# A change to a kernel

A Trainium2 kernel in raw Bass. Each change is traced through the code before it is run; then its result is given, and at the end why.

## The inputs

From the reference program:

~~~python
kernel_name = 'mk_seq_postln_d1_jaxref_r4_68da40'
~~~

The reference program's inputs, by name, type and shape:

~~~text
L0_attn_x: float32 [8, 2048, 256]
L0_attn_q_w: float32 [256, 256]
L0_attn_q_b: float32 [256]
L0_attn_k_w: float32 [256, 256]
L0_attn_k_b: float32 [256]
L0_attn_v_w: float32 [256, 256]
L0_attn_v_b: float32 [256]
L0_attn_conv_w: float32 [256, 1, 3]
L0_attn_conv_b: float32 [256]
L0_attn_out_w: float32 [256, 256]
L0_attn_out_b: float32 [256]
L0_ffn_ln_gamma: float32 [256]
L0_ffn_ln_beta: float32 [256]
L0_ffn_fc1_q: int32 [256, 1024]
L0_ffn_fc1_scales: float32 [2, 1024]
L0_ffn_fc1_bias: float32 [1024]
L0_ffn_fc2_q: int32 [1024, 256]
L0_ffn_fc2_scales: float32 [8, 256]
L0_ffn_fc2_bias: float32 [256]
~~~

## The kernel

This version passes the check below. Parts that the changes do not touch are left out, as marked.

~~~python
from contextlib import ExitStack
import concourse.bass as bass
from concourse import mybir
F32 = mybir.dt.float32
F32R = mybir.dt.float32r
I32 = mybir.dt.int32
ALU = mybir.AluOpType
ACT = mybir.ActivationFunctionType
AX = mybir.AxisListType
P = 128
B, N, C = 8, 2048, 256
H, D = 16, 16
NK = N // 2
F = 1024
QB = 512
NB = B * N // QB
BPB = N // QB
CC = C // P
FC = F // P
TT = QB // P
KB = QB // 2
KT = NK // P
G = 4
HG = H // G
KROWS = 3 * D
HALF = P // 2
VC = 2 * D
DEN = NB * H // P
STEPS = G * KT
LEAD = 12
EPS = 1e-5
QB_C, KB_C, VB_C, CB_C, GA_C, BE_C, CW_C, B1_C = 0, 2, 4, 6, 8, 10, 12, 18
NCOLS = B1_C + FC
OB_R, B2_R, S1_R, S2_R = 0, C, 2 * C, 2 * C + CC * F
NROWS = S2_R + FC * C
def build_layer(nc, x, wq_t, wk_t, wv_t, wo_t, w1_q, w2_q, cols, rows, out):
    x_blk = x.rearrange("(n t p) c -> n p t c", t=TT, p=P)
    out_blk = out.rearrange("(n t p) c -> n p t c", t=TT, p=P)
    scratch = lambda name, shape: nc.dram_tensor(name, shape, F32, kind="Internal").ap()
# ... lines 40 to 46 left out
    with ExitStack() as whole:
        keep = lambda name, shape, dt=F32: whole.enter_context(nc.sbuf_tensor(name, shape, dt))
        col = keep("col", [P, NCOLS])
        ident = keep("ident", [P, P])
# ... lines 51 to 58 left out
        with ExitStack() as until_finish:
            room = lambda name, shape, dt=F32: until_finish.enter_context(nc.sbuf_tensor(name, shape, dt))
# ... lines 61 to 64 left out
            q_loaded = [until_finish.enter_context(nc.semaphore(f"q_loaded{g}")) for g in range(G)]
            kv_loaded = [until_finish.enter_context(nc.semaphore(f"kv_loaded{g}")) for g in range(G)]
# ... lines 67 to 70 left out
def stage(nc):
    ctx = ExitStack()
    sb = lambda name, shape, dt=F32: ctx.enter_context(nc.sbuf_tensor(name, shape, dt))
    ps = lambda name, shape: ctx.enter_context(nc.psum_tensor(name, shape, F32))
    sem = lambda name: ctx.enter_context(nc.semaphore(name))
    return ctx, sb, ps, sem
def load_q(sp, e, n, g):
    for h in range(2):
        for r, src in enumerate((e["q_hi_d"], e["q_hi_d"], e["q_lo_d"])):
            heads = src[n][g * HG * D:(g + 1) * HG * D, :].rearrange("(a h d) t -> h d a t", h=2, d=D)
            at = h * HALF + r * D
            sp.dma_start(e["q_s"][g][at:at + D, :, :].bitcast(F32), heads[h]).then_inc(e["q_loaded"][g], 16)
def load_kv(sp, e, b, g):
    for h in range(2):
        for r, src in enumerate((e["k_hi_d"], e["k_lo_d"], e["k_hi_d"])):
            heads = src[b][g * HG * D:(g + 1) * HG * D, :].rearrange("(a h d) t -> h d a t", h=2, d=D)
            at = h * HALF + r * D
            sp.dma_start(e["k_s"][g][at:at + D, :, :].bitcast(F32), heads[h]).then_inc(e["kv_loaded"][g], 16)
    vs = e["v_d"][b].rearrange("(t p) c -> p t c", p=P)[:, :, g * HG * VC:(g + 1) * HG * VC]
    sp.dma_start(e["v_s"][g][:, :, :, :].rearrange("p t h c -> p t (h c)"), vs).then_inc(e["kv_loaded"][g], 16)
def setup(nc, e):
    col, ident, wo, b1, b1_half, ob, b2_half = (e[k] for k in ("col", "ident", "wo", "b1", "b1_half", "ob", "b2_half"))
    qb_scaled, minus_half = e["qb_scaled"], e["minus_half"]
    ctx, sb, ps, sem = stage(nc)
    with ctx:
# ... lines 96 to 108 left out
        FH = FC // 2
# ... lines 110 to 131 left out
        def _(pool):
            pool.memset(ones[:, :], 1.0).then_inc(consts, 1)
            pool.memset(half[:, :], 0.5).then_inc(consts, 1)
            pool.memset(minus_half[:, :], -0.5).then_inc(consts, 1)
            pool.memset(ident[:, :], 0.0).then_inc(masked, 1)
            pool.wait_ge(masked, 1)
            pool.affine_select(out=ident[:, :], in_=ident[:, :], compare_op=ALU.not_equal, fill=1.0, base=0,
                               pattern=[[-1, P]], channel_multiplier=1).then_inc(masked, 1)
            pool.wait_ge(masked, 2)
            for g in range(G):
                for h in range(2):
                    pool.memset(e["k_s"][g][h * HALF + 2 * D:(h + 1) * HALF, :, :].bitcast(F32), 1.0)\
                        .then_inc(masked, 1)
            pool.wait_ge(masked, 2 + 2 * G)
# ... lines 146 to 148 left out
        @block.scalar
        def _(act):
            act.wait_ge(w2_loaded, 3 * 16)
            for k in (0, FH):
                nc.scalar.activation(w2_s[:, k:k + FH, :], w2_s[:, k:k + FH, :], ACT.Copy, scale=0.25)\
                    .then_inc(scaled, 1)
        @block.tensor
        def _(pe):
            pe.wait_ge(consts, 3)
            pe.wait_ge(small_loaded, 2 * 16)
            pe.matmul(b2_ps[:, :], half[:, :], row[:, B2_R:B2_R + C], start=True, stop=True).then_inc(bias_up, 1)
            pe.wait_ge(w1_up, CC)
            for f in range(FC):
                for c in range(CC):
                    last = pe.matmul(b1_ps[:, f:f + 1], w1_f[:, c, f * P:(f + 1) * P], col[:, BE_C + c:BE_C + c + 1],
                                     start=c == 0, stop=c == CC - 1)
            last.then_inc(b1_done, 1)
            pe.wait_ge(vb_up, CC)
            pe.wait_ge(wo_loaded, 16)
            for c in range(CC):
                pe.matmul(ob_ps[:, :], vb_wide[:, c, :], wo[:, c, :], start=c == 0, stop=False)
            pe.matmul(ob_ps[:, :], ones[0:1, :], row[:, OB_R:OB_R + C], start=False, stop=True).then_inc(bias_up, 1)
        @block.vector
        def _(dve):
# ... lines 173 to 203 left out
def project(nc, e):
    x_blk, col, ident, wq, wk, wv, qb_scaled = (
        e[k] for k in ("x_blk", "col", "ident", "wq", "wk", "wv", "qb_scaled"))
    q_hi_d, q_lo_d, k_hi_d, k_lo_d, v_d = (e[k] for k in ("q_hi_d", "q_lo_d", "k_hi_d", "k_lo_d", "v_d"))
    ctx, sb, ps, sem = stage(nc)
    with ctx:
        two = range(2)
# ... lines 211 to 220 left out
        v_f = [sb(f"v_f{i}", [P, KB // P, H, VC]) for i in two]
        xt_ps = [ps(f"xt_ps{c}", [P, QB]) for c in range(CC)]
        q_ps = [ps(f"q_ps{c}", [P, QB]) for c in range(CC)]
        k_ps, v_ps = ps("k_ps", [P, CC, KB]), ps("v_ps", [P, KB // P, C])
        x_loaded = [sem(f"x_loaded{j}") for j in range(BPB)]
        stored = [sem(f"stored{i}") for i in two]
        turned, xt_up, edge_up, acc_up, conv_up = (sem(n) for n in ("turned", "xt_up", "edge_up", "acc_up", "conv_up"))
        q_mm, k_mm, v_mm = sem("q_mm"), sem("k_mm"), sem("v_mm")
        q_up, k_up, v_up = sem("q_up"), sem("k_up"), sem("v_up")
        hi_up, lo_up, ones_up = sem("hi_up"), sem("lo_up"), sem("ones_up")
        begun = sem("sp_begun1")
        ST = 5 * 16
        block = ctx.enter_context(nc.Block())
        def each_block(eng, start, end):
            with eng.Fori(0, B - 1) as b:
                for j in range(BPB):
                    start(b, j + 1)
                    end(b, j)
            for j in range(BPB):
                if j + 1 < BPB:
                    start(B - 1, j + 1)
                end(B - 1, j)
        @block.sync
        def _(sp):
            def load(b, j):
                sp.dma_start(x_in[j][:, :, :], x_blk[BPB * b + j]).then_inc(x_loaded[j], 16)
            def store(b, j):
# ... lines 248 to 254 left out
                sp.dma_start(by_row(q_lo_d[m]), q_lo[i][:, :, :].bitcast(F32)).then_inc(stored[i], 16)
                keys = slice(j * KB, (j + 1) * KB)
                sp.dma_start(by_row(k_hi_d[b])[:, :, keys], k_hi[i][:, :, :].bitcast(F32)).then_inc(stored[i], 16)
                sp.dma_start(by_row(k_lo_d[b])[:, :, keys], k_lo[i][:, :, :].bitcast(F32)).then_inc(stored[i], 16)
                sp.dma_start(by_row(v_d[b][keys, :]), v_f[i][:, :, :, :].rearrange("p t h c -> p t (h c)"))\
                    .then_inc(stored[i], 16)
            sp.sem_inc(begun, 1)
            for given in (edge_up, conv_up, k_up, *stored):
                sp.sem_inc(given, 1)
            sp.sem_inc(v_mm, 2)
            sp.sem_inc(q_mm, 1 + CC)
            sp.sem_inc(lo_up, 3)
            sp.sem_inc(v_up, 3)
            for j in range(BPB):
                load(0, j)
            with sp.Fori(0, B - 1) as b:
                for j in range(BPB):
                    sp.wait_ge(turned, CC * (BPB * b + j + 1))
                    sp.wait_ge(begun, 1)
                    load(b + 1, j)
# ... lines 275 to 284 left out
        def _(pe):
            def turn(b, j):
                m, i = BPB * b + j, j % 2
                pe.wait_ge(x_loaded[j % BPB], 16 * (b + j // BPB + 1))
                for c in range(CC):
                    pe.wait_ge(xt_up, CC * m + c + 1)
                    for t in range(TT):
                        last = pe.transpose(xt_ps[c][:, t * P:(t + 1) * P], x_in[j % BPB][:, t, c * P:(c + 1) * P],
                                            ident[:, :])
                    last.then_inc(turned, 1)
            def products(b, j):
                m, i = BPB * b + j, j % 2
                pe.wait_ge(xt_up, CC * m + 2 * CC)
                for h in range(CC):
                    pe.wait_ge(q_up, CC * m + h + 1)
                    for c in range(CC):
                        last = pe.matmul(q_ps[h][:, :], wq[:, c, h * P:(h + 1) * P], x_t[i][:, c, 1:QB + 1],
                                         start=c == 0, stop=c == CC - 1)
                    last.then_inc(q_mm, 1)
                pe.wait_ge(conv_up, 1 + CC * m + CC)
                pe.wait_ge(k_up, 1 + CC * m)
                for h in range(CC):
                    for c in range(CC):
                        last = pe.matmul(k_ps[:, h, :], wk[:, c, h * P:(h + 1) * P], conv[i][:, c, :],
                                         start=c == 0, stop=c == CC - 1)
                last.then_inc(k_mm, 1)
                pe.wait_ge(v_up, 3 + 2 * m)
                for t in range(KB // P):
                    for c in range(CC):
                        last = pe.matmul(v_ps[:, t, :], conv[i][:, c, t * P:(t + 1) * P], wv[:, c, :],
                                         start=c == 0, stop=c == CC - 1)
                last.then_inc(v_mm, 1)
            turn(0, 0)
            each_block(pe, turn, products)
        @block.scalar
        def _(act):
            def turned_out(b, j):
                m, i = BPB * b + j, j % 2
                act.wait_ge(q_mm, 1 + CC * m)
                act.wait_ge(edge_up, 1 + m)
                for c in range(CC):
                    act.wait_ge(turned, CC * m + c + 1)
                    nc.scalar.activation(x_t[i][:, c, 1:QB + 1], xt_ps[c][:, :], ACT.Copy).then_inc(xt_up, 1)
            def products_out(b, j):
                m, i = BPB * b + j, j % 2
                act.wait_ge(lo_up, 1 + 2 * m)
                for h in range(CC):
                    act.wait_ge(q_mm, 1 + CC * m + h + 1 + CC)
                    nc.scalar.activation(q_f[i][:, h, :], q_ps[h][:, :], ACT.Identity,
                                         bias=qb_scaled[:, h:h + 1], scale=float(D) ** -0.5).then_inc(q_up, 1)
                act.wait_ge(k_mm, m + 1)
                for h in range(CC):
                    nc.scalar.activation(k_f[i][:, h, :], k_ps[:, h, :], ACT.Identity,
                                         bias=col[:, KB_C + h:KB_C + h + 1]).then_inc(k_up, 1)
                act.wait_ge(stored[i], 1 + BPB * ST // 2 * b + ST * (j // 2))
                act.wait_ge(v_mm, 1 + m + 2)
                nc.scalar.activation(v_f[i][:, :, :, 0:D], v_ps[:, :, :].rearrange("p t (h d) -> p t h d", h=H),
                                     ACT.Copy).then_inc(v_up, 2)
            act.sem_inc(xt_up, CC)
            act.sem_inc(q_up, CC)
            act.wait_ge(ones_up, 2)
            turned_out(0, 0)
            each_block(act, turned_out, products_out)
        @block.vector
        def _(dve):
            def convolve(b, j):
                m, i = BPB * b + j, j % 2
                dve.wait_ge(conv_up, 1 + CC * m)
                if j % BPB == 0:
                    dve.memset(x_t[i][:, :, 0:1], 0.0).then_inc(edge_up, 1)
                else:
                    dve.tensor_copy(x_t[i][:, :, 0:1], x_t[1 - i][:, :, QB:QB + 1]).then_inc(edge_up, 1)
                dve.wait_ge(edge_up, 1 + m + 1)
# ... lines 358 to 360 left out
                for c in range(CC):
                    dve.tensor_scalar(acc[0][:, c, :], x_t[i][:, c, 0:QB:2], w(c, 0), col[:, CB_C + c:CB_C + c + 1],
                                      ALU.mult, ALU.add).then_inc(acc_up, 1)
                for c in range(CC):
                    dve.wait_ge(acc_up, 2 * CC * m + c + 1)
                    dve.scalar_tensor_tensor(out=acc[1][:, c, :], in0=x_t[i][:, c, 1:QB:2], scalar=w(c, 1),
                                             in1=acc[0][:, c, :], op0=ALU.mult, op1=ALU.add).then_inc(acc_up, 1)
                for c in range(CC):
                    dve.wait_ge(acc_up, 2 * CC * m + CC + c + 1)
                    dve.scalar_tensor_tensor(out=conv[i][:, c, :], in0=x_t[i][:, c, 2:QB + 1:2], scalar=w(c, 2),
                                             in1=acc[1][:, c, :], op0=ALU.mult, op1=ALU.add).then_inc(conv_up, 1)
            def upper_halves(b, j):
                m, i = BPB * b + j, j % 2
                dve.wait_ge(stored[i], 1 + BPB * ST // 2 * b + ST * (j // 2))
                dve.wait_ge(q_up, CC * m + 2 * CC)
                dve.tensor_copy(q_hi[i][:, :, :], q_f[i][:, :, :]).then_inc(hi_up, 1)
                dve.wait_ge(k_up, 1 + CC * m + CC)
                dve.tensor_copy(k_hi[i][:, :, :], k_f[i][:, :, :]).then_inc(hi_up, 1)
            convolve(0, 0)
            each_block(dve, convolve, upper_halves)
        @block.gpsimd
        def _(pool):
            for i in two:
                pool.memset(v_f[i][:, :, :, :], 1.0).then_inc(ones_up, 1)
            with pool.Fori(0, B) as b:
                for j in range(BPB):
                    m, i = BPB * b + j, j % 2
                    pool.wait_ge(stored[i], 1 + BPB * ST // 2 * b + ST * (j // 2))
                    pool.wait_ge(hi_up, 2 * m + 1)
                    pool.tensor_tensor(q_lo[i][:, :, :], q_f[i][:, :, :], q_hi[i][:, :, :].bitcast(F32),
                                       ALU.subtract).then_inc(lo_up, 1)
                    pool.wait_ge(hi_up, 2 * m + 2)
                    pool.tensor_tensor(k_lo[i][:, :, :], k_f[i][:, :, :], k_hi[i][:, :, :].bitcast(F32),
                                       ALU.subtract).then_inc(lo_up, 1)
def attention(nc, e):
    o_d, all_dens, all_rdens, ident, q_s, k_s, v_s, q_loaded, kv_loaded = (
        e[k] for k in ("o_d", "all_dens", "all_rdens", "ident", "q_s", "k_s", "v_s", "q_loaded", "kv_loaded"))
    ctx, sb, ps, sem = stage(nc)
    with ctx:
        two, groups = range(2), range(G)
        RING = 3
        probs = [sb(f"probs{i}", [P, HG, QB]) for i in two]
        half_max = [sb(f"half_max{i}", [P, TT * HG, 2]) for i in two]
        neg_max = [sb(f"neg_max{i}", [P, TT * HG]) for i in two]
        max_row = [sb(f"max_row{i}", [TT * HG, P], F32R) for i in two]
        o_sb = [sb(f"o_sb{i}", [P, QB]) for i in two]
        dens, rdens = [sb(f"dens{k}", [P, QB]) for k in range(DEN - 1)], [sb(f"rdens{k}", [P, QB]) for k in range(DEN - 1)]
        score_ps = [ps(f"score_ps{i}", [P, 2, QB]) for i in two]
        spare_ps = [ps(f"spare_ps{i}", [P, QB]) for i in range(RING)]
        pv_ps = ps("pv_ps", [P, QB])
        m_loaded = [sem(f"m_loaded{g}") for g in groups]
        o_stored = [sem(f"o_stored{i}") for i in two]
        first_mm, first_used, maxed, turned, row_up = (
            sem(n) for n in ("first_mm", "first_used", "maxed", "max_turned", "row_up"))
        scored, exped, pv_done, o_up = (sem(n) for n in ("scored", "exped", "pv_done", "o_up"))
        den_loaded, rden_up, rden_stored = sem("early_den_loaded"), sem("early_rden_up"), sem("early_rden_stored")
        begun = sem("sp_begun2")
        QL, KVL, ML, OS = 6 * 16, 7 * 16, 2 * 16, 16
        half_rows = range(2)
        TURN = (2 * KT - LEAD) % KT
        def bank(s, u):
            return spare_ps[(4 * s + u + (s - TURN - 1 + KT) // KT) % RING]
        assert (4 * STEPS + G) % RING == 0
        block = ctx.enter_context(nc.Block())
        @block.sync
        def _(sp):
            def load_max(n, g):
                sp.wait_ge(row_up, 1 + G * n + g + 1)
                sp.wait_ge(begun, 1)
                for h in half_rows:
                    at = h * HALF + KROWS
                    row = q_s[g][at:at + 1, :, :].rearrange("p a (t q) -> p (a t) q", t=TT)
                    sp.dma_start(row.bitcast(F32), max_row[g % 2][h * 2 * TT:(h + 1) * 2 * TT, :].bitcast(F32))\
                        .then_inc(m_loaded[g], 16)
            def one_block(n, refill, next_kv):
                for g in groups:
                    if g + 1 < G:
                        load_max(n, g + 1)
                    elif refill:
                        load_max(n + 1, 0)
                    if refill:
                        if next_kv is None:
                            sp.wait_ge(scored, 2 * (STEPS * n + KT * (g + 1)))
                        else:
                            sp.wait_ge(pv_done, STEPS * n + KT * (g + 1) + 2)
                            sp.wait_ge(begun, 1)
                            load_kv(sp, e, next_kv, g)
                            sp.wait_ge(kv_loaded[g], KVL * (next_kv + 1))
                        sp.wait_ge(begun, 1)
                        load_q(sp, e, n + 1, g)
                    sp.wait_ge(o_up, 1 + G * n + g + 1)
                    sp.wait_ge(begun, 1)
                    heads = o_d[n][g * HG:(g + 1) * HG, :, :].rearrange("h c t -> (h c) t")
                    sp.dma_start(heads, o_sb[g % 2][:, :]).then_inc(o_stored[g % 2], 16)
            sp.sem_inc(begun, 1)
            for given in (*o_stored, *m_loaded, o_up, row_up):
                sp.sem_inc(given, 1)
            for g in groups[1:]:
                load_kv(sp, e, 0, g)
                load_q(sp, e, 0, g)
            load_max(0, 0)
            with sp.Fori(0, B - 1) as b:
                for j in range(BPB):
                    one_block(BPB * b + j, True, b + 1 if j == BPB - 1 else None)
            for j in range(BPB - 1):
                one_block(BPB * (B - 1) + j, True, None)
            for i in two:
                sp.wait_ge(o_stored[i], 1 + OS * (DEN - 1) * P // H * G // 2)
            for k in range(DEN - 1):
                sp.dma_start(dens[k][:, :], all_dens[k]).then_inc(den_loaded, 16)
            one_block(NB - 1, False, None)
            sp.wait_ge(rden_up, DEN - 1)
            for k in range(DEN - 1):
                sp.dma_start(all_rdens[k], rdens[k][:, :]).then_inc(rden_stored, 16)
            sp.wait_ge(rden_stored, 16 * (DEN - 1))
            for i in two:
                sp.wait_ge(o_stored[i], 1 + OS * NB * G // 2)
        @block.tensor
        def _(pe):
            def first(n, part, keys):
                g, r = part // KT % G, part % KT
                n1 = n + part // STEPS
                if r == 0 and keys == 0:
                    pe.wait_ge(q_loaded[g], QL * (n1 + 1))
                    if isinstance(n1, int) and n1 == 0:
                        pe.wait_ge(kv_loaded[g], KVL)
                t, a, u = r // 2, r % 2, 2 * keys + 1
                s = part - LEAD
                behind_turn = s % KT == TURN + 1 and s > TURN - KT
                if behind_turn and keys == 1:
                    pe.wait_ge(row_up, 1 + G * n + (s - TURN - 1 + KT) // KT + 1)
                near = s % KT == TURN + 1 and keys == 0
                pe.wait_ge(first_used, 4 * (STEPS * n + part) + u + 1 + near)
                for h in half_rows:
                    at = slice(h * HALF, h * HALF + KROWS)
                    pe.matmul(bank(s, 2 * keys + h)[:, :], q_s[g][at, a, t * P:(t + 1) * P],
                              k_s[g][at, a, keys * 512:(keys + 1) * 512], start=True, stop=True)\
                        .then_inc(first_mm, 1)
            def turn_max(n, s, more):
                g = (s - TURN) // KT + 1
                pe.wait_ge(maxed, G * n + g + 1)
                pe.wait_ge(first_used, 4 * STEPS * n + (4 * (s + LEAD) + 2 if more else 4 * STEPS) + RING)
                pe.transpose(bank(s, 4)[0:TT * HG, 0:P], neg_max[g % 2][:, :], ident[:, :]).then_inc(turned, 1)
            def scores(n, s, a):
                n, s = (n + 1, 0) if s == STEPS else (n, s)
                g, t = s // KT, s % KT
                if t == 0 and a == 0:
                    pe.wait_ge(m_loaded[g], 1 + ML * (n + 1))
                pe.wait_ge(exped, 2 * (STEPS * n + s) + a + 1)
                for h in half_rows:
                    at = slice(h * HALF, h * HALF + KROWS + 1)
                    last = pe.matmul(score_ps[a][:, h, :], k_s[g][at, a, t * P:(t + 1) * P],
                                     q_s[g][at, a, :], start=True, stop=True)
                last.then_inc(scored, 1)
            def weigh(n, s):
                g, t = s // KT, s % KT
                if t == 0:
                    pe.wait_ge(o_up, 1 + G * n + g)
                pe.wait_ge(exped, 2 * (STEPS * n + s) + 4)
                for h in range(HG):
                    last = pe.matmul(pv_ps[h * VC:(h + 1) * VC, :], v_s[g][:, t, h, :], probs[s % 2][:, h, :],
                                     start=t == 0, stop=t == KT - 1)
                last.then_inc(pv_done, 1)
            def one_block(n, more):
                for s in range(STEPS):
                    ahead = more or s + LEAD < STEPS
                    follow = more or s + 1 < STEPS
                    for a in half_rows:
                        if ahead:
                            first(n, s + LEAD, a)
                        if follow:
                            scores(n, s + 1, a)
                    weigh(n, s)
                    if s % KT == TURN and (more or s + KT < STEPS):
                        turn_max(n, s, more or s + LEAD < STEPS)
            pe.sem_inc(first_used, RING)
            pe.sem_inc(exped, 2)
            for part in range(LEAD):
                for keys in half_rows:
                    first(0, part, keys)
                if part - LEAD == TURN - KT:
                    turn_max(0, part - LEAD, True)
            scores(0, 0, 0)
            scores(0, 0, 1)
            with pe.Fori(0, NB - 1) as n:
                one_block(n, True)
            one_block(NB - 1, False)
        @block.scalar
        def _(act):
            def exps(n, s):
                n, s = (n + 1, 0) if s == STEPS else (n, s)
                k = STEPS * n + s
                for a in range(2):
                    if a == 0:
                        act.wait_ge(pv_done, k + 1)
                    act.wait_ge(scored, 2 * k + a + 1)
                    nc.scalar.activation(probs[s % 2][:, 2 * a:2 * a + 2, :], score_ps[a][:, :, :], ACT.Exp)\
                        .then_inc(exped, 1)
            def one_block(n, more):
                for s in range(STEPS):
                    if more or s + 1 < STEPS:
                        exps(n, s + 1)
                    if s % KT == KT - 1:
                        g = s // KT
                        act.wait_ge(o_stored[g % 2], 1 + OS * 2 * n + OS * (g // 2))
                        act.wait_ge(pv_done, STEPS * n + s + 1 + 2)
                        nc.scalar.activation(o_sb[g % 2][:, :], pv_ps[:, :], ACT.Copy).then_inc(o_up, 1)
            act.sem_inc(pv_done, 2)
            exps(0, 0)
            with act.Fori(0, NB - 1) as n:
                one_block(n, True)
            one_block(NB - 1, False)
        @block.vector
        def _(dve):
            def maxima(n, part):
                g, r = part // KT % G, part % KT
                t, a = r // 2, r % 2
                for u in range(4):
                    h, keys = u % 2, u // 2
                    i = 4 * (STEPS * n + part) + u
                    dve.wait_ge(first_mm, i + 1)
                    c = (2 * h + a) * TT + t
                    dve.reduce_max(half_max[g % 2][:, c, keys:keys + 1], bank(part - LEAD, u)[:, :], AX.X)\
                        .then_inc(first_used, 1)
                if r == KT - 1:
                    dve.wait_ge(first_used, 4 * (STEPS * n + part + 1) + RING)
                    dve.tensor_reduce(neg_max[g % 2][:, :], half_max[g % 2][:, :, :], AX.X, ALU.max, negate=True)\
                        .then_inc(maxed, 1)
            def rows(n, s):
                g = (s - TURN) // KT + 1
                n, g = (n + 1, 0) if g == G else (n, g)
                slot, full = (g - 2, n + 1) if g >= 2 else (g + 2, n)
                dve.wait_ge(m_loaded[slot], 1 + ML * full)
                dve.wait_ge(turned, G * n + g + 1)
                dve.tensor_copy(max_row[g % 2][:, :], bank(s, 4)[0:TT * HG, 0:P]).then_inc(row_up, 1)
            def one_block(n, more):
                for s in range(STEPS):
                    if more or s + LEAD < STEPS:
                        maxima(n, s + LEAD)
                    if s % KT == TURN and (more or s + KT < STEPS):
                        rows(n, s)
            for part in range(LEAD):
                maxima(0, part)
                if part - LEAD == TURN - KT:
                    rows(0, part - LEAD)
            with dve.Fori(0, NB - 1) as n:
                one_block(n, True)
            one_block(NB - 1, False)
            dve.wait_ge(den_loaded, 16 * (DEN - 1))
            for k in range(DEN - 1):
                dve.reciprocal(rdens[k][:, :], dens[k][:, :]).then_inc(rden_up, 1)
def finish(nc, e):
    x_blk, out_blk, o_d, rden_d, all_dens, all_rdens, ident, wo = (
        e[k] for k in ("x_blk", "out_blk", "o_d", "rden_d", "all_dens", "all_rdens", "ident", "wo"))
    w1_hi, w1_lo, w2_hi, w2_lo, b1, b1_half, ob, b2_half, minus_half = (
        e[k] for k in ("w1_hi", "w1_lo", "w2_hi", "w2_lo", "b1", "b1_half", "ob", "b2_half", "minus_half"))
    ctx, sb, ps, sem = stage(nc)
    with ctx:
        two = range(2)
        RING = 4
        UNROLL = 4
        x_in = [sb(f"x_res{i}", [P, TT, C]) for i in two]
        num = [sb(f"num{i}", [P, CC, QB]) for i in two]
        rden = [sb(f"rden{i}", [P, CC, QB]) for i in two]
        r1, x1, hid, r3 = (sb(name, [P, TT, C]) for name in ("r1", "x1", "hid", "r3"))
        x1_b2 = [sb(f"x1_b2_{i}", [P, TT, C]) for i in range(UNROLL)]
        h_hi, h_lo = sb("h_hi", [P, CC, QB], F32R), sb("h_lo", [P, CC, QB], F32R)
        tanh, y = [sb(f"tanh{i}", [P, QB]) for i in two], [sb(f"y{i}", [P, QB]) for i in two]
        act_f = [sb(f"act_f{i}", [P, QB]) for i in range(RING)]
        a_hi = [sb(f"a_hi{i}", [P, FC, QB], F32R) for i in two]
        a_lo = [sb(f"a_lo{i}", [P, FC, QB], F32R) for i in two]
        y_out = [sb(f"y_out{i}", [P, TT, C]) for i in two]
        dens, rdens = sb("last_dens", [P, QB]), sb("last_rdens", [P, QB])
        stats = [sb(f"stats{i}", [P, TT, 6]) for i in range(3)]
        mv = [sb(f"mv{i}", [P, TT, 2]) for i in range(3)]
        var_e = [sb(f"var_e{i}", [P, TT]) for i in range(3)]
        rstd = [sb(f"rstd{i}", [P, TT]) for i in range(3)]
        proj_ps = [ps(f"proj_ps{i}", [P, 2, C]) for i in two]
        ht_ps = [ps(f"ht_ps{c}", [P, QB]) for c in range(CC)]
        fc1_ps = [ps(f"fc1_ps{i}", [P, QB]) for i in two]
        fc2_ps = [ps(f"fc2_ps{i}", [P, 2, C]) for i in two]
        den_loaded, rden_stored = sem("den_loaded"), sem("rden_stored")
        in_loaded = [sem(f"in_loaded{i}") for i in two]
# ... lines 644 to 652 left out
        LD = (1 + 2 * CC) * 16
        SN = 2 * TT + 1
        FIRST, LAST = -2, NB + 1
        TURNS = (NB - 4) // UNROLL
        block = ctx.enter_context(nc.Block())
        class Round:
            def __init__(self, i, k):
                self.i, self.k, self.n = i, k, UNROLL * i + 2 + k
            def has(self, d):
                return not isinstance(self.i, int) or 0 <= self.n + d < NB
            def buf(self, d, count=2):
                return (2 + self.k + d) % count
            def pair(self, d):
                return 2 * self.i + (2 + self.k + d) // 2
        def rounds(eng, body):
            for n in range(FIRST, 2):
                body(Round(0, n - 2))
            with eng.Fori(0, TURNS) as i:
                for k in range(UNROLL):
                    body(Round(i, k))
            for n in range(2 + UNROLL * TURNS, LAST + 1):
                body(Round(TURNS, n - 2 - UNROLL * TURNS))
        @block.sync
        def _(sp):
            def load(n, j):
                sp.dma_start(x_in[j][:, :, :], x_blk[n]).then_inc(in_loaded[j], 16)
                for c in range(CC):
                    heads = slice(c * P // D, (c + 1) * P // D)
                    sp.dma_start(num[j][:, c, :], o_d[n][heads, 0:D, :]).then_inc(in_loaded[j], 16)
                    each_row = rden_d[n][heads, :].unsqueeze(1).to_broadcast([P // D, D, QB])
                    sp.dma_start(rden[j][:, c, :], each_row).then_inc(in_loaded[j], 16)
            def body(r):
                n = r.n
                if r.has(0) and r.has(2):
                    sp.wait_ge(r1_up, 2 * n + 3)
                    sp.wait_ge(sp_begun, 1)
                    load(n + 2, r.buf(2))
                if r.has(-2):
                    sp.wait_ge(y_up, 1 + TT * n - TT)
                    sp.wait_ge(sp_begun, 1)
                    sp.dma_start(out_blk[n - 2], y_out[r.buf(-2)][:, :, :]).then_inc(out_stored[r.buf(-2)], 16)
            sp.sem_inc(sp_begun, 1)
            for given in (fc1_mm, ht_mm, *out_stored, hlo_up, r1_up, r3_up, x1b_up, y_up):
                sp.sem_inc(given, 1)
            sp.sem_inc(fc2_mm, 3)
            for j in two:
                load(j, j)
# ... lines 700 to 707 left out
        def _(pe):
            def project_out(n, j):
                pe.wait_ge(attn_up, n + 1)
                pe.wait_ge(r1_up, 1 + 2 * n)
                for t in range(TT):
                    for c in range(CC):
                        last = pe.matmul(proj_ps[t // 2][:, t % 2, :], num[j][:, c, t * P:(t + 1) * P], wo[:, c, :],
                                         start=c == 0, stop=c == CC - 1)
                    if t % 2:
                        last.then_inc(proj_mm, 1)
            def turn_hidden(n):
                pe.wait_ge(hid_up, TT * n + TT)
                pe.wait_ge(hlo_up, 1 + CC * n)
                for c in range(CC):
                    for t in range(TT):
                        last = pe.transpose(ht_ps[c][:, t * P:(t + 1) * P], hid[:, t, c * P:(c + 1) * P], ident[:, :])
                    last.then_inc(ht_mm, 1)
            def fc1(n, f):
                if f == 0:
                    pe.wait_ge(hlo_up, 1 + CC * n + CC)
                pe.wait_ge(pre_up, FC * 2 * n + 2 * f + 2)
                cut = slice(f * P, (f + 1) * P)
                pairs = [(w, h, c) for c in range(CC) for w, h in ((w1_hi, h_hi), (w1_lo, h_hi), (w1_hi, h_lo))]
                for i, (w, h, c) in enumerate(pairs):
                    last = pe.matmul(fc1_ps[f % 2][:, :], w[:, c, cut], h[:, c, :], start=i == 0,
                                     stop=i == len(pairs) - 1)
                last.then_inc(fc1_mm, 1)
            def fc2(n, j, part):
                if part == 0:
                    pe.wait_ge(alo_up, FC * n + FC + RING)
                    pe.wait_ge(r3_up, 1 + 2 * n)
                t, half = part // 2, part % 2
                cut = slice(t * P, (t + 1) * P)
                for f in range(half * FC // 2, (half + 1) * FC // 2):
                    for i, (a, w) in enumerate(((a_hi, w2_hi), (a_hi, w2_lo), (a_lo, w2_hi))):
                        last = pe.matmul(fc2_ps[t // 2][:, t % 2, :], a[j][:, f, cut], w[:, f, :],
                                         start=f == 0 and i == 0, stop=f == FC - 1 and i == 2)
                if part % 4 == 3:
                    last.then_inc(fc2_mm, 1)
            def body(r):
                n = r.n
                for f in range(FC):
                    if r.has(0):
                        fc1(n, f)
                    if f == 0 and r.has(1):
                        project_out(n + 1, r.buf(1))
                    if f == FC - 1 and r.has(1):
                        turn_hidden(n + 1)
                    if r.has(-1):
                        for part in {FC - 2: (), FC - 1: (FC - 2, FC - 1)}.get(f, (f,)):
                            fc2(n - 1, r.buf(-1), part)
            rounds(pe, body)
        @block.scalar
        def _(act):
            def hidden_hi(n):
                act.wait_ge(fc1_mm, 1 + FC * n)
                for c in range(CC):
                    act.wait_ge(ht_mm, 1 + CC * n + c + 1)
                    nc.scalar.activation(h_hi[:, c, :], ht_ps[c][:, :], ACT.Copy).then_inc(hhi_up, 1)
            def body(r):
                n = r.n
                if r.has(0):
                    for f in range(FC):
                        act.wait_ge(act_up, FC * n + f + 1)
                        act.wait_ge(fc1_mm, 1 + FC * n + f + 1)
                        nc.scalar.activation(tanh[f % 2][:, :], fc1_ps[f % 2][:, :], ACT.Tanh,
                                             bias=b1_half[:, f:f + 1], scale=0.5).then_inc(pre_up, 1)
                        nc.scalar.activation(y[f % 2][:, :], fc1_ps[f % 2][:, :], ACT.Identity,
                                             bias=b1[:, f:f + 1]).then_inc(pre_up, 1)
                if r.has(1):
                    hidden_hi(n + 1)
            act.sem_inc(pre_up, 4)
            act.sem_inc(act_up, 2)
            rounds(act, body)
        @block.vector
        def _(dve):
            def statistics(n, k, src):
                for t in range(TT):
                    dve.bn_stats(stats[k][:, t, :], src[:, t, :]).then_inc(st[k], 1)
                dve.drain()
                for t in range(TT):
                    dve.bn_aggr(mv[k][:, t, :], stats[k][:, t, :]).then_inc(st[k], 1)
                dve.wait_ge(st[k], SN * n + 2 * TT)
                dve.tensor_scalar(var_e[k][:, :], mv[k][:, :, 1], EPS, None, ALU.add).then_inc(st[k], 1)
            def normalise(n, k, src, dst, up):
                dve.wait_ge(pw[k], n + 1)
                for t in range(TT):
                    dve.tensor_scalar(dst[:, t, :], src[:, t, :], mv[k][:, t, 0:1], rstd[k][:, t:t + 1],
                                      ALU.subtract, ALU.mult).then_inc(up, 1)
            def residual_1(n, j):
                dve.wait_ge(xob_up, n + 1)
                for a in two:
                    dve.wait_ge(proj_mm, 2 * n + a + 1)
                    dve.tensor_tensor(r1[:, 2 * a:2 * a + 2, :], proj_ps[a][:, :, :], x_in[j][:, 2 * a:2 * a + 2, :],
                                      ALU.add).then_inc(r1_up, 1)
            def residual_3(n, slot):
                dve.wait_ge(x1b_up, 1 + n + 1)
                dve.wait_ge(y_up, 1 + TT * n)
                for a in two:
                    dve.wait_ge(fc2_mm, 2 * n + a + 1 + 3)
                    dve.tensor_tensor(r3[:, 2 * a:2 * a + 2, :], fc2_ps[a][:, :, :],
                                      x1_b2[slot][:, 2 * a:2 * a + 2, :], ALU.add).then_inc(r3_up, 1)
            def hidden_lo(n):
                for c in range(CC):
                    dve.wait_ge(hhi_up, CC * n + c + 1)
                    dve.tensor_tensor(h_lo[:, c, :], ht_ps[c][:, :], h_hi[:, c, :].bitcast(F32), ALU.subtract)\
                        .then_inc(hlo_up, 1)
            def activate(n, j, f):
                dve.wait_ge(alo_up, FC * n + f + 1)
                dve.wait_ge(pre_up, FC * 2 * n + 2 * f + 2 + 4)
                dve.scalar_tensor_tensor(out=act_f[f % RING][:, :], in0=tanh[f % 2][:, :], scalar=1.0,
                                         in1=y[f % 2][:, :], op0=ALU.add, op1=ALU.mult).then_inc(act_up, 1)
                if f == 0:
                    dve.wait_ge(fc2_mm, 2 * n + 1)
                dve.wait_ge(act_up, FC * n + f + 3)
                dve.tensor_copy(a_hi[j][:, f, :], act_f[f % RING][:, :]).then_inc(ahi_up, 1)
            def body(r):
                n = r.n
                tile = (lambda f: activate(n, r.buf(0), f)) if r.has(0) else (lambda f: None)
                if r.has(-2):
                    residual_3(n - 2, r.buf(-2, UNROLL))
# ... lines 829 to 856 left out
                tile(7)
            dve.sem_inc(alo_up, RING)
            dve.wait_ge(den_loaded, 16)
            dve.reciprocal(rdens[:, :], dens[:, :]).then_inc(rden_up, 1)
            rounds(dve, body)
        @block.gpsimd
        def _(pool):
            def root(n, k):
                pool.wait_ge(st[k], SN * (n + 1))
                pool.tensor_tensor(rstd[k][:, :], var_e[k][:, :], minus_half[:, :], ALU.pow).then_inc(pw[k], 1)
            def lower(n, j, f):
                pool.wait_ge(ahi_up, FC * n + f + 1)
                pool.tensor_tensor(a_lo[j][:, f, :], act_f[f % RING][:, :], a_hi[j][:, f, :].bitcast(F32), ALU.subtract)\
                    .then_inc(alo_up, 1)
            def body(r):
# ... lines 872 to 898 left out
def kernel(L0_attn_x, L0_attn_q_w, L0_attn_q_b, L0_attn_k_w, L0_attn_k_b, L0_attn_v_w, L0_attn_v_b, L0_attn_conv_w,
# ... lines 900 to 904 left out
    def by_channel(v):
        return np.asarray(v).reshape(-1, P).T
# ... lines 907 to 921 left out
    args = {k: nc.dram_tensor(k + "_in", v.shape, mybir.dt.from_np(v.dtype), kind="ExternalInput").ap()
            for k, v in arrays.items()}
    out = nc.dram_tensor("y_out_d", (B * N, C), F32, kind="ExternalOutput").ap()
# ... lines 925 to 928 left out
~~~

## The check

Each version is built for the chip and then run in the instruction-level simulator with its race detector on. The run must end, and the outputs must be finite and agree with the reference within bounds. A version can fail by a data race, a semaphore race, a deadlock, NaN or inf, wrong values, a read of memory that it has not written, or a refusal by the build. The simulator fills memory that was never written with NaN and refuses most reads of bytes that still belong to an earlier tile. The race detector takes semaphore waits and drains, with what follows from them, as order. Queue order serves between TensorE's matmuls and transposes, except in the row-tile case below; on another engine it does not order a compute instruction's write after an earlier compute instruction's read, whatever the distance. It also counts as data races, when nothing orders them, two engines on one PSUM bank and 32-partition quadrant, reads included; two matmuls from different row tiles of one tiling mode into one bank and quadrant; and two Pool instructions in which different Q7 cores both read or both write the same 16 partitions, the cores being counted from each operand's start partition. A wait on an engine's compute instruction covers its earlier compute instructions. Most reads of SBUF or PSUM bytes last written under another tensor's name are refused, padding included.

## Change 1, to the kernel above

~~~diff
--- before.py
+++ after.py
@@ -400,13 +400,13 @@
         two, groups = range(2), range(G)
         RING = 3
         probs = [sb(f"probs{i}", [P, HG, QB]) for i in two]
-        half_max = [sb(f"half_max{i}", [P, TT * HG, 2]) for i in two]
+        half_max = [sb(f"half_max{i}", [P, 2, 2 * TT, 2]) for i in two]
         neg_max = [sb(f"neg_max{i}", [P, TT * HG]) for i in two]
         max_row = [sb(f"max_row{i}", [TT * HG, P], F32R) for i in two]
         o_sb = [sb(f"o_sb{i}", [P, QB]) for i in two]
         dens, rdens = [sb(f"dens{k}", [P, QB]) for k in range(DEN - 1)], [sb(f"rdens{k}", [P, QB]) for k in range(DEN - 1)]
-        score_ps = [ps(f"score_ps{i}", [P, 2, QB]) for i in two]
-        spare_ps = [ps(f"spare_ps{i}", [P, QB]) for i in range(RING)]
+        score_ps = [ps(f"score_ps{i}", [P, QB]) for i in range(RING)]
+        first_ps = [ps(f"first_ps{i}", [P, 2, NK // 2]) for i in two]
         pv_ps = ps("pv_ps", [P, QB])
         m_loaded = [sem(f"m_loaded{g}") for g in groups]
         o_stored = [sem(f"o_stored{i}") for i in two]
@@ -418,8 +418,9 @@
         QL, KVL, ML, OS = 6 * 16, 7 * 16, 2 * 16, 16
         half_rows = range(2)
         TURN = (2 * KT - LEAD) % KT
+        AFTER = TURN + 2
         def bank(s, u):
-            return spare_ps[(4 * s + u + (s - TURN - 1 + KT) // KT) % RING]
+            return score_ps[(4 * s + u + (s - AFTER + KT) // KT) % RING]
         assert (4 * STEPS + G) % RING == 0
         block = ctx.enter_context(nc.Block())
         @block.sync
@@ -440,7 +441,7 @@
                         load_max(n + 1, 0)
                     if refill:
                         if next_kv is None:
-                            sp.wait_ge(scored, 2 * (STEPS * n + KT * (g + 1)))
+                            sp.wait_ge(scored, 4 * (STEPS * n + KT * (g + 1)))
                         else:
                             sp.wait_ge(pv_done, STEPS * n + KT * (g + 1) + 2)
                             sp.wait_ge(begun, 1)
@@ -484,39 +485,38 @@
                     pe.wait_ge(q_loaded[g], QL * (n1 + 1))
                     if isinstance(n1, int) and n1 == 0:
                         pe.wait_ge(kv_loaded[g], KVL)
-                t, a, u = r // 2, r % 2, 2 * keys + 1
-                s = part - LEAD
-                behind_turn = s % KT == TURN + 1 and s > TURN - KT
-                if behind_turn and keys == 1:
-                    pe.wait_ge(row_up, 1 + G * n + (s - TURN - 1 + KT) // KT + 1)
-                near = s % KT == TURN + 1 and keys == 0
-                pe.wait_ge(first_used, 4 * (STEPS * n + part) + u + 1 + near)
+                t, a = r // 2, r % 2
+                pe.wait_ge(first_used, 2 * (STEPS * n + part) + keys + 1)
                 for h in half_rows:
                     at = slice(h * HALF, h * HALF + KROWS)
-                    pe.matmul(bank(s, 2 * keys + h)[:, :], q_s[g][at, a, t * P:(t + 1) * P],
-                              k_s[g][at, a, keys * 512:(keys + 1) * 512], start=True, stop=True)\
-                        .then_inc(first_mm, 1)
-            def turn_max(n, s, more):
+                    last = pe.matmul(first_ps[keys][:, h, :], q_s[g][at, a, t * P:(t + 1) * P],
+                                     k_s[g][at, a, keys * 512:(keys + 1) * 512], start=True, stop=True)
+                last.then_inc(first_mm, 1)
+            def turn_max(n, s):
                 g = (s - TURN) // KT + 1
                 pe.wait_ge(maxed, G * n + g + 1)
-                pe.wait_ge(first_used, 4 * STEPS * n + (4 * (s + LEAD) + 2 if more else 4 * STEPS) + RING)
-                pe.transpose(bank(s, 4)[0:TT * HG, 0:P], neg_max[g % 2][:, :], ident[:, :]).then_inc(turned, 1)
-            def scores(n, s, a):
+                if s > 0:
+                    pe.wait_ge(exped, 4 * (STEPS * n + s + 1) + 2 + RING)
+                pe.transpose(bank(s + 1, 4)[0:TT * HG, 0:P], neg_max[g % 2][:, :], ident[:, :]).then_inc(turned, 1)
+            def scores(n, s, a, more):
                 n, s = (n + 1, 0) if s == STEPS else (n, s)
                 g, t = s // KT, s % KT
                 if t == 0 and a == 0:
                     pe.wait_ge(m_loaded[g], 1 + ML * (n + 1))
-                pe.wait_ge(exped, 2 * (STEPS * n + s) + a + 1)
+                behind_turn = t == AFTER
+                if behind_turn and a == 1 and (more or s + KT - 2 < STEPS):
+                    pe.wait_ge(row_up, 1 + G * n + g + 2)
+                near = behind_turn and a == 0
+                pe.wait_ge(exped, 4 * (STEPS * n + s) + 2 * a + 2 + near)
                 for h in half_rows:
                     at = slice(h * HALF, h * HALF + KROWS + 1)
-                    last = pe.matmul(score_ps[a][:, h, :], k_s[g][at, a, t * P:(t + 1) * P],
-                                     q_s[g][at, a, :], start=True, stop=True)
-                last.then_inc(scored, 1)
+                    pe.matmul(bank(s, 2 * a + h)[:, :], k_s[g][at, a, t * P:(t + 1) * P],
+                              q_s[g][at, a, :], start=True, stop=True).then_inc(scored, 1)
             def weigh(n, s):
                 g, t = s // KT, s % KT
                 if t == 0:
                     pe.wait_ge(o_up, 1 + G * n + g)
-                pe.wait_ge(exped, 2 * (STEPS * n + s) + 4)
+                pe.wait_ge(exped, 4 * (STEPS * n + s + 1) + RING)
                 for h in range(HG):
                     last = pe.matmul(pv_ps[h * VC:(h + 1) * VC, :], v_s[g][:, t, h, :], probs[s % 2][:, h, :],
                                      start=t == 0, stop=t == KT - 1)
@@ -529,19 +529,19 @@
                         if ahead:
                             first(n, s + LEAD, a)
                         if follow:
-                            scores(n, s + 1, a)
+                            scores(n, s + 1, a, more)
                     weigh(n, s)
                     if s % KT == TURN and (more or s + KT < STEPS):
-                        turn_max(n, s, more or s + LEAD < STEPS)
-            pe.sem_inc(first_used, RING)
-            pe.sem_inc(exped, 2)
+                        turn_max(n, s)
+            pe.sem_inc(first_used, 2)
+            pe.sem_inc(exped, RING)
             for part in range(LEAD):
                 for keys in half_rows:
                     first(0, part, keys)
                 if part - LEAD == TURN - KT:
-                    turn_max(0, part - LEAD, True)
-            scores(0, 0, 0)
-            scores(0, 0, 1)
+                    turn_max(0, part - LEAD)
+            scores(0, 0, 0, True)
+            scores(0, 0, 1, True)
             with pe.Fori(0, NB - 1) as n:
                 one_block(n, True)
             one_block(NB - 1, False)
@@ -550,12 +550,10 @@
             def exps(n, s):
                 n, s = (n + 1, 0) if s == STEPS else (n, s)
                 k = STEPS * n + s
-                for a in range(2):
-                    if a == 0:
-                        act.wait_ge(pv_done, k + 1)
-                    act.wait_ge(scored, 2 * k + a + 1)
-                    nc.scalar.activation(probs[s % 2][:, 2 * a:2 * a + 2, :], score_ps[a][:, :, :], ACT.Exp)\
-                        .then_inc(exped, 1)
+                act.wait_ge(pv_done, k + 1)
+                for u in range(HG):
+                    act.wait_ge(scored, 4 * k + u + 1)
+                    nc.scalar.activation(probs[s % 2][:, u, :], bank(s, u)[:, :], ACT.Exp).then_inc(exped, 1)
             def one_block(n, more):
                 for s in range(STEPS):
                     if more or s + 1 < STEPS:
@@ -575,16 +573,14 @@
             def maxima(n, part):
                 g, r = part // KT % G, part % KT
                 t, a = r // 2, r % 2
-                for u in range(4):
-                    h, keys = u % 2, u // 2
-                    i = 4 * (STEPS * n + part) + u
-                    dve.wait_ge(first_mm, i + 1)
-                    c = (2 * h + a) * TT + t
-                    dve.reduce_max(half_max[g % 2][:, c, keys:keys + 1], bank(part - LEAD, u)[:, :], AX.X)\
+                for keys in half_rows:
+                    dve.wait_ge(first_mm, 2 * (STEPS * n + part) + keys + 1)
+                    dve.reduce_max(half_max[g % 2][:, :, a * TT + t, keys], first_ps[keys][:, :, :], AX.X)\
                         .then_inc(first_used, 1)
                 if r == KT - 1:
-                    dve.wait_ge(first_used, 4 * (STEPS * n + part + 1) + RING)
-                    dve.tensor_reduce(neg_max[g % 2][:, :], half_max[g % 2][:, :, :], AX.X, ALU.max, negate=True)\
+                    dve.wait_ge(first_used, 2 * (STEPS * n + part + 1) + 2)
+                    halves = half_max[g % 2][:, :, :, :].rearrange("p h c k -> p (h c) k")
+                    dve.tensor_reduce(neg_max[g % 2][:, :], halves, AX.X, ALU.max, negate=True)\
                         .then_inc(maxed, 1)
             def rows(n, s):
                 g = (s - TURN) // KT + 1
@@ -592,7 +588,7 @@
                 slot, full = (g - 2, n + 1) if g >= 2 else (g + 2, n)
                 dve.wait_ge(m_loaded[slot], 1 + ML * full)
                 dve.wait_ge(turned, G * n + g + 1)
-                dve.tensor_copy(max_row[g % 2][:, :], bank(s, 4)[0:TT * HG, 0:P]).then_inc(row_up, 1)
+                dve.tensor_copy(max_row[g % 2][:, :], bank(s + 1, 4)[0:TT * HG, 0:P]).then_inc(row_up, 1)
             def one_block(n, more):
                 for s in range(STEPS):
                     if more or s + LEAD < STEPS:
~~~

### Trace

**1. Hunks in order.**
- Buffers: `half_max` becomes `[P, 2, 2*TT, 2]`. `score_ps` becomes three one-bank tiles and `first_ps` two `[P, 2, 512]` tiles.
- `AFTER = 6`; `bank` now indexes `score_ps` and steps at `s % 8 == 6`.
- SP: the `scored` threshold goes from 2 to 4 per step.
- `first`: `first_used` and `first_mm` now count 2 per part, and the `row_up` wait leaves it.
- `turn_max`: waits on `exped` and uses `bank(s + 1, 4)`.
- `scores`: writes `bank(s, 2a+h)` with one `scored` per matmul, and gains the `row_up` and `near` waits.
- `weigh`: new `exped` threshold. Given counts: `first_used` 2, `exped` 3.
- `exps`: four single-bank activations. `maxima`: two two-bank reductions. `rows`: reads `bank(s + 1, 4)`.

**2. PSUM space and legality.** 3 + 2·2 + 1 = 8 banks, exactly the eight the PSUM page gives. `first_ps[keys][:, h, :]` is 512 fp32, one bank per matmul output. SBUF size of `half_max` is unchanged at 32 elements per partition. Fits.

**3. Index of the maxima.** Old column: `(2h+a)*TT+t` = 8h+4a+t. New: `[h, a*TT+t]` with 8 columns per h gives 8h+4a+t. `reduce_max` takes [P,2,512] and writes `half_max[...][:, :, a*TT+t, keys]`, shape [P,2]. In the rearrange `(h c)`, h has stride 16 and c has stride 2 with count 8, so they merge to [P,16,2], reduced into the 16 columns of `neg_max`. DVE reads PSUM fp32 here, with one PSUM input, which is legal. Every element is written: t 0..3, a 0..1, keys 0..1, both h.

**4. Can `first` overwrite a tile still being reduced?** Before global part p, keys k, PE waits for `first_used` ≥ 2p+k+1. Given 2, the reduction of part p-1 with the same keys brings 2+2(p-1)+k+1 = 2p+k+1. At p=0 the thresholds are 1 and 2, met by the gift. At p=17, keys 0: 35, which is part 16 keys 0. The reader waits for `first_mm` ≥ 2p+k+1, the increment sits on the h=1 matmul, and the TensorE page has matmuls complete in program order. Row tile h always goes to its own bank h, so no two row tiles meet in a bank. Ordered.

**5. `half_max` and `neg_max` reuse on DVE.** Queue order does not protect a write after a read. `tensor_reduce` for group g increments `maxed`; PE waits for it in `turn_max`; `rows` waits for `turned` after part 8g+8; group g+2 begins at part 8g+16. That chain also covers `neg_max`. Read after write: `first_used` ≥ 2(part+1)+2 equals all reductions plus the gift, so the reduction sees finished data.

**6. Ring arithmetic, first group.** Index is 4s+u+(s+2)//8 mod 3.
- (5,0..3): 20..23 → banks 2,0,1,2. Turn at s=4: bank(5,4)=24 → 0.
- (6,0..3): 25..28 → banks 1,2,0,1. (7,0): 29 → 2.
So the turn takes precisely the slot between (5,3) and (6,0).
- Middle: (13,1)=54 → 0; turn bank(13,4)=57 → 0; (14,0)=58 → 1.
- Last in a block: turn bank(29,4)=120+3=123 → 0; (30,0)=124 → 1; bank(32,0)=132 → 0, matching bank(0,0) of the next n. The assert 132 % 3 = 0 holds.

**7. Do the `exped` waits free the right bank?** Exp i done means `exped` = 3+i+1. Ordinary slot i reuses i-3, so it needs i+1; the pair's larger u is 2a+1, giving 4k+2a+2, as written.
- At (6,0) and (6,1), the earlier users are exps 22 and 23, needing 27. The wait is 24+2+1 = 27.
- (6,2) follows the turn: `row_up` ≥ 1+4n+g+2, and turn g+1 yields 1+4n+(g+1)+1, equal.
- (6,3) on bank 1 follows exp 24, needing 28; the wait is 24+2+2 = 28.
- (7,1)=30 → bank 0 follows (6,2), exp 26, needing 30; the wait is 28+2 = 30.
- Turn at s=4: its bank was used by exp 21, needing 25; the wait is 4·5+2+3 = 25.
Each reuse of a bank last written by a score matmul passes through `scored` and `exped`, so alternating row tiles in one bank are separated too.

**8. The prologue turn.** `turn_max(0, -4)` has no `exped` wait. bank(-3,4) = -12+4-1 = -9 → 0, unused in this stage so far. But `scores(0,0,0)` writes bank(0,0)=0 without a `row_up` wait: can it hit the row before DVE copies it? It waits for `m_loaded[0]` ≥ 33, two DMAs plus the gift; `load_max(0,0)` issues them only after `row_up` ≥ 2, which needs the DVE copy. Covered through SP and the DMA.

**9. The last block.** Turns run for s+8<32: s=4, 12, 20. The `row_up` wait in `scores` needs s+6<32: s=6, 14, 22. Same set. At s=30 `near` still asks for 120+3 = 123 relative to the block, the value after all exps of step 29, which ACT reaches. A stricter wait, but satisfiable.

**10. Is there a wait cycle?** In PE step s, `scores(s+1,0)` needs exp (s,2), or (s,3) with `near`. Those need `pv_done` ≥ s+1, given by weigh(s-2). `scores(s+1,1)` needs exp (s+1,0), so `pv_done` ≥ s+2, given by weigh(s-1); both precede. `weigh` needs 4(s+1)+3, all four exps of s.
At s=7 ACT issues exps(8) before the `o_sb` copy, and that copy waits only for weigh(7). Exp (9,0), needed in PE step 8, comes after the copy, whose weigh(7) is already issued. `turn_max` at s=4 needs exp (5,1), available by weigh(3), and `maxed` from part 15, issued before. DVE reaches `rows` after part 16, which PE issued before the turn. No cycle.

**11. ACT and SP sides.** `probs[s % 2][:, u, :]` takes `bank(s, u)`, and `scores` put head pair (a,h) at u=2a+h, the old order. `pv_done` ≥ k+1 is weigh k-2, freeing the slot. SP's `scored` ≥ 4(32n+8(g+1)) is the last score matmul of the group, earlier `first` reads included, so `load_q` is safe. Row 48 rewrites follow `row_up`, hence a later PE transpose.

**12. Bank sharing and semaphores.** DVE's read of the turn bank follows ACT's exp (5,1) via `exped`, PE and `turned`; exp (6,2) follows via `row_up` and `scored`. Prologue alike through `m_loaded`. `exped` and `first_used` take PE's gifts and then a single engine's increments; the full counts in the waits include the gifts. `row_up` cannot run ahead, since the next row needs a later PE transpose.

**13. Weighing.** The attention stage is printed whole; the omitted lines of `setup`, `convolve`, `store` and `body` are outside the change. The riskiest access is the overwrite of the turn bank: by (6,2), closed by the `row_up` wait in `scores`, and by (0,0), closed by `m_loaded[g]`. No fault was found, so the forecast is a pass.

Verdict before the run: it passes the check (chance of passing: 90 in 100).

### Result

The version passed the check. It also gave the right result on a Trainium2 chip.

## Why change 1 passed

A near version failed with a data race:

~~~text
PsumBankConflict: PSUM bank conflict (core 0): PE WRITE(score_ps2) and the earlier Activation READ(score_ps2) both use PSUM bank 2, partitions 0-31, and nothing orders them: the earlier instruction is Activation instruction #4441 and engine PE is only synchronized with Activation instructions through #4440.
Prior Instruction I-4883 : ACT Activation wait:S[scored]>=4088 out=[dt.float32@probs1_set+1536:[[2048, 128], [1, 512]]] in=[dt.float32@score_ps2_set:[[512, 128], [1, 512]], 0, 1, 0] func=ActivationFunctionType.Exp  update:S[exped]++1
[cut]
~~~

From that version to this one:

~~~diff
--- before.py
+++ after.py
@@ -504,6 +504,6 @@
                 if t == 0 and a == 0:
                     pe.wait_ge(m_loaded[g], 1 + ML * (n + 1))
-                behind_turn = t == AFTER and (more or s + KT - 2 < STEPS)
-                if behind_turn and a == 1:
+                behind_turn = t == AFTER
+                if behind_turn and a == 1 and (more or s + KT - 2 < STEPS):
                     pe.wait_ge(row_up, 1 + G * n + g + 2)
                 near = behind_turn and a == 0
~~~

The place most easily broken is the last block's step 30. `bank` adds `(s - AFTER + KT) // KT`, so it skips a ring slot at steps 6, 14, 22 and 30. The last block makes no turn at step 28, because `s + KT < STEPS` is 36 < 32. The slots run (29,3) = 122, bank 2; (30,0) = 124, bank 1; (30,1) = 125, bank 2. So (30,1) overwrites the bank that exp (29,3) reads, and PE must wait for that last exp.

The near version had the `more or s + KT - 2 < STEPS` test inside `behind_turn`, so `near` was false there. Its message names the Exp with `S[scored]>=4088`, which is 4·1021 + 3 + 1, step 29 of block 31. That exp brings `exped` to 3 + 4088 = 4091, but PE waited for 4·1022 + 2 = 4090, one instruction short. The message names only a PE write to `score_ps2`; the writer is likely the h = 1 matmul of step 30.

Here `behind_turn = t == AFTER` keeps `near` true, so the wait is 4091, while the `row_up` wait alone is dropped where no row comes. The deciding rule, that two engines on one bank and quadrant need order, comes from the message and from the PSUM page of the Trainium skill.

The trace in hindsight. The forecast was right. One statement in step 10 is too strong: the `o_sb` copy does not wait "only for weigh(7)", since `exps` is followed there by a wait on `o_stored[g % 2]` as well. That wait asks for the store made two groups earlier, so it adds no cycle. No other false step was found. Step 7 decided it: "(6,0) and (6,1)" reuse the banks of exps 22 and 23 and need 27, which `near` supplies. Step 9 recounted 123 for step 30, the right value, but called it "A stricter wait, but satisfiable" without saying that the bank index skips a slot there although no turn is made, so the wait is needed. Step 13 accordingly named the turn bank as the riskiest place and not bank 2 at (30,1). The result settles for this version the deadlock question of step 10 and the orders in steps 4 to 8 and 12. No step relied on left-out lines.

To carry over. When a ring index skips a slot for an occasional extra user, check the iterations where that user is absent but the skip remains: the wait for the slot before the skip must stay, even if the wait on the extra user goes.
